# A change to a kernel

A Trainium2 kernel in raw Bass. Each change is traced through the code before it is run; then its result is given, and at the end why.

## The inputs

From the reference program:

~~~python
kernel_name = 'mk_adj_preln_d1_adj_r2_b6136f'
_drawn_inputs = setup_inputs
def setup_inputs(seed: int=0):
    np.random.seed(seed)
    _w = jnp.asarray
    def _rec_inputs():
        import jax
        import jax.numpy as jnp
        _gk = jax.random.key(seed)
        x = 0.0002141 + 1 * jax.random.normal(jax.random.fold_in(_gk, 1), (8192, 64), jnp.float32)
        _w = (1.0 + jnp.arange(8192, dtype=jnp.float32)) ** (-0.5)
        _w = _w / _w.mean()
        _pij = jnp.clip(0.000976562 * _w[:, None] * _w[None, :], 0.0, 1.0)
        _a = jax.random.uniform(jax.random.fold_in(_gk, 2), (8192, 8192)) < _pij
        _a = jnp.logical_or(_a, jnp.eye(8192, dtype=bool))
        _af = _a.astype(jnp.float32)
        _af = _af * jax.random.uniform(jax.random.fold_in(_gk, 3), (8192, 8192), jnp.float32, 0.05, 1)
        adj = _af
        return (x, adj)
    x, adj = _rec_inputs()
    def _L0_gnn_setup():
        import jax, jax.numpy as jnp
        import numpy as np
        N, D = (6144, 64)
        def _ggc(x, adj, W, wih, whh, bih, bhh):
            m = adj @ (x @ W)
            gi = m @ wih.T + bih
            gh = x @ whh.T + bhh
            i_r, i_z, i_n = jnp.split(gi, 3, axis=-1)
            h_r, h_z, h_n = jnp.split(gh, 3, axis=-1)
            r = jax.nn.sigmoid(i_r + h_r)
            z = jax.nn.sigmoid(i_z + h_z)
            n = jnp.tanh(i_n + r * h_n)
            return (1.0 - z) * n + z * x
        key = jax.random.key(seed)
        ks = jax.random.split(key, 8)
        s = 1.0 / np.sqrt(D)
        return {'x': jax.random.normal(ks[0], (N, D), jnp.float32), 'adj': jax.random.uniform(ks[1], (N, N), jnp.float32), 'W1': jax.random.normal(ks[2], (D, D), jnp.float32) * s, 'wih1': jax.random.normal(ks[3], (3 * D, D), jnp.float32) * s, 'whh1': jax.random.normal(ks[4], (3 * D, D), jnp.float32) * s, 'bih1': jnp.zeros((3 * D,), jnp.float32), 'bhh1': jnp.zeros((3 * D,), jnp.float32), 'W2': jax.random.normal(ks[5], (D, D), jnp.float32) * s, 'wih2': jax.random.normal(ks[6], (3 * D, D), jnp.float32) * s, 'whh2': jax.random.normal(ks[7], (3 * D, D), jnp.float32) * s, 'bih2': jnp.zeros((3 * D,), jnp.float32), 'bhh2': jnp.zeros((3 * D,), jnp.float32)}
    _L0_gnn_all = _L0_gnn_setup()
    _L0_gnn_in = {k: v for k, v in _L0_gnn_all.items() if k in ('W1', 'wih1', 'whh1', 'bih1', 'bhh1', 'W2', 'wih2', 'whh2', 'bih2', 'bhh2')}
    del _L0_gnn_all
    return {'x': x, 'adj': adj, 'L0_gnn_W1': _L0_gnn_in['W1'], 'L0_gnn_wih1': _L0_gnn_in['wih1'], 'L0_gnn_whh1': _L0_gnn_in['whh1'], 'L0_gnn_bih1': _L0_gnn_in['bih1'], 'L0_gnn_bhh1': _L0_gnn_in['bhh1'], 'L0_gnn_W2': _L0_gnn_in['W2'], 'L0_gnn_wih2': _L0_gnn_in['wih2'], 'L0_gnn_whh2': _L0_gnn_in['whh2'], 'L0_gnn_bih2': _L0_gnn_in['bih2'], 'L0_gnn_bhh2': _L0_gnn_in['bhh2']}
def setup_inputs(seed=0):
    import zlib
    import numpy as np
    out = dict(_drawn_inputs(seed))
    spreads = {'L0_gnn_bih1': (0.0, 0.328),
     'L0_gnn_bhh1': (0.0, 0.573),
     'L0_gnn_bih2': (0.0, 0.33),
     'L0_gnn_bhh2': (0.0, 0.543)}
    factors = {}
    for name, (base, spread) in spreads.items():
        noise = np.random.default_rng([zlib.crc32(name.encode()), seed]).standard_normal(out[name].shape)
        drawn = base * np.exp(spread * noise) if base else spread * noise
        out[name] = jnp.asarray(drawn.astype(out[name].dtype))
    for name, factor in factors.items():
        out[name] = (out[name] * factor).astype(out[name].dtype)
    return out
~~~

## The kernel

This version passes the check below. Parts that the changes do not touch are left out, as marked.

~~~python
import concourse.bass as bass
from concourse import mybir
from contextlib import ExitStack
def adjacency_gru_two_layers(nc: bass.Bass, adj: bass.AP, x: bass.AP, consts: bass.AP, out: bass.AP):
    fp32, bf16 = mybir.dt.float32, mybir.dt.bfloat16
    ALU, ACT, AX = mybir.AluOpType, mybir.ActivationFunctionType, mybir.AxisListType
    N, D = 8192, 64
    P = 128
    BLK = 512
    NB = N // BLK
    C = BLK // P
    FAR = NB - 2
    RING = FAR // 2
    STAGES = 2
    TILES = NB * NB
    PAIRS = FAR // 2
    Q = 4
    BQ = NB // Q
    EPS = 1e-5
    Y2, Y1 = slice(0, D), slice(D, 2 * D)
    LO, HI = slice(0, D), slice(D, 2 * D)
    WG = [slice(0, 256), slice(256, 512)]
    BIAS = [slice(512, 768), slice(768, 1024)]
    BHH = [slice(1024, 1152), slice(1152, 1280)]
    W = [slice(1280, 1344), slice(1344, 1408)]
    IDENT = slice(1408, 1536)
    ctx = ExitStack()
    with ctx:
        def sb(name, shape, dt=fp32):
            return ctx.enter_context(nc.sbuf_tensor(name, shape, dt))
        def pb(name, shape):
            return ctx.enter_context(nc.psum_tensor(name, shape, fp32))
        def sem(name):
            return ctx.enter_context(nc.semaphore(name))
        cst = sb("cst", [P, 1536])
        eps = sb("eps", [P, 1])
        zeros = sb("zeros", [P, BLK], bf16)
        y = sb("y", [P, NB, C, 2 * D])
        feat = sb("feat", [P, NB, BLK])
        h_tok = sb("h_tok", [P, NB * C, D])
        ring = sb("ring", [P, RING, C, BLK])
        near = sb("near", [P, 2, C, BLK])
        diag = sb("diag", [P, C, BLK])
        stage = sb("stage", [P, STAGES, C, 2 * D])
        cat = sb("cat", [P, BLK])
        m_sum = sb("m_sum", [P, BLK])
        m_up = sb("m_up", [P, BLK])
# ... lines 48 to 53 left out
        h_new = sb("h_new", [P, C, D])
        hT_new = sb("hT_new", [D, BLK])
        y2_new = sb("y2_new", [P, C, D])
        x_blk = sb("x_blk", [P, C, D])
        ln_stat = sb("ln_stat", [P, Q, 3, BQ * C])
        ln_sq = diag[:, :, :].rearrange("p c (k d) -> p (c k) d", d=D)
        acc_low = pb("acc_low", [P, BLK])
        acc_up = pb("acc_up", [P, BLK])
# ... lines 62 to 64 left out
        t_ps = pb("t_ps", [P, BLK])
        y_ps = pb("y_ps", [P, C, D])
        consts_in = sem("consts_in")
        x_in = [sem(f"x_in{k}") for k in range(Q)]
        zeros_set = sem("zeros_set")
        eps_set = sem("eps_set")
        x_squared = sem("x_squared")
        x_centred = sem("x_centred")
        squares_summed = sem("squares_summed")
        std_ready = sem("std_ready")
        h0_ready = sem("h0_ready")
        h0_transposed = sem("h0_transposed")
        h0T_copied = sem("h0T_copied")
        y1_multiplied = sem("y1_multiplied")
        y1_copied = sem("y1_copied")
# ... lines 80 to 83 left out
        tile_done = sem("tile_done")
        up_read = sem("up_read")
        low_read = sem("low_read")
        up_moved = sem("up_moved")
        low_moved = sem("low_moved")
        diag_moved = sem("diag_moved")
        cat_h = sem("cat_h")
        cat_m = sem("cat_m")
        gates_done = sem("gates_done")
# ... lines 93 to 97 left out
        hT_done = sem("hT_done")
        hT_ready = sem("hT_ready")
        h_kept = sem("h_kept")
        y2_done = sem("y2_done")
        y2_new_ready = sem("y2_new_ready")
        y2_ready = sem("y2_ready")
        diag_m2_done = sem("diag_m2_done")
        near_m2_done = sem("near_m2_done")
        diag_m2_moved = sem("diag_m2_moved")
        near_m2_moved = sem("near_m2_moved")
        held_read = sem("held_read")
        x_blk_in = sem("x_blk_in")
        out_ready = sem("out_ready")
        out_written = sem("out_written")
        dve_step = sem("dve_step")
# ... lines 113 to 115 left out
        from_one = {"pool": [h_kept], "pe": [gates_done], "dve": [up_read, low_read, held_read, y2_ready]}
        block = ctx.enter_context(nc.Block())
        def within(v, low, high):
            if isinstance(v, int):
                return v
            return nc.s_assert_within(v, low, high, skip_runtime_bounds_check_because="the branch taken bounds it")
        @block.sync
        def _(sp):
            sp.dma_start(h_tok[:, 0:BQ * C, :], x[:, 0:BQ * C, :]).then_inc(x_in[0], 16)
            sp.dma_start(cst[:, :], consts).then_inc(consts_in, 16)
            for k in range(1, Q):
                part = slice(k * BQ * C, (k + 1) * BQ * C)
                sp.dma_start(h_tok[:, part, :], x[:, part, :]).then_inc(x_in[k], 16)
# ... lines 129 to 161 left out
                def row_b():
                    row = sp.snap(within(j, 0, q))
                    col = sp.snap(within(q - j, 0, q))
                    sp.wait_ge(tile_done, done)
                    sp.sem_inc(sp_passed, 1)
                    sp.dma_start(ring[:, s], adj[row, col]).then_inc(ring_in[s], 16)
# ... lines 168 to 189 left out
        def _(pool):
            def stage_first(s, t, need):
                b = s % STAGES
                if s == NB - 2:
                    g, split = t + 1, NB - 1
                elif s == NB - 1:
                    g, split = t, None
                else:
                    g, split = t + 2 + s, NB - 2 - s
                if split is None or isinstance(t, int):
                    g = g if isinstance(g, int) else pool.snap(g)
                    need()
                    pool.tensor_copy(stage[:, b, :, Y1], y[:, g, :, Y1]).then_inc(stage_ready, 1)
                    return
                with pool.If(t < split):
                    gu = pool.snap(within(g, 0, NB - 1))
                    need()
                    pool.tensor_copy(stage[:, b, :, Y1], y[:, gu, :, Y1]).then_inc(stage_ready, 1)
                with pool.Else():
                    gl = pool.snap(within(g - NB, 0, NB - 1))
                    need()
                    pool.tensor_copy(stage[:, b, :, :], y[:, gl, :, :]).then_inc(stage_ready, 1)
            def stage_again(s, j, need, least=0):
                b = s % STAGES
                if least > s:
                    ga = pool.snap(within(NB - j + s, 0, NB - 1))
                    need()
                    pool.tensor_copy(stage[:, b, :, Y2], y[:, ga, :, Y2]).then_inc(stage_ready, 1)
                    return
                if s >= PAIRS - 1:
                    need()
                    pool.tensor_copy(stage[:, b, :, Y2], y[:, s + 2, :, Y2]).then_inc(stage_ready, 1)
                    return
                with pool.If(j > s):
                    ga = pool.snap(within(NB - j + s, 0, NB - 1))
                    need()
                    pool.tensor_copy(stage[:, b, :, Y2], y[:, ga, :, Y2]).then_inc(stage_ready, 1)
                with pool.Else():
                    need()
                    pool.tensor_copy(stage[:, b, :, Y2], y[:, s + 2, :, Y2]).then_inc(stage_ready, 1)
            def keep_h(row, count):
                at = pool.snap(row * C) if not isinstance(row, int) else row * C
                pool.wait_ge(hT_ready, count)
                pool.sem_inc(pool_passed, 1)
                pool.tensor_copy(feat[LO, row], hT_new[:, :])
                pool.tensor_copy(h_tok[:, bass.ds(at, C), :], h_new[:, :, :]).then_inc(h_kept, 1)
            def cat_hidden(row, count):
                pool.wait_ge(gates_done, count + 1)
                pool.sem_inc(pool_passed, 1)
                pool.tensor_copy(cat[LO, :], feat[LO, row]).then_inc(cat_h, 1)
            for s in from_one["pool"]:
                pool.sem_inc(s, 1)
            pool.memset(eps[:, :], EPS).then_inc(eps_set, 1)
            pool.memset(zeros[:, :], 0.0).then_inc(zeros_set, 1)
            pool.wait_ge(y1_copied, NB)
            for s in range(STAGES):
                stage_first(s, 0, lambda: None)
            with pool.Fori(0, NB) as t:
                for s in range(NB):
                    n = s + STAGES
                    done = pool.snap(NB * t + s + 1)
                    def need():
                        pool.wait_ge(tile_done, done)
                        pool.sem_inc(pool_passed, 1)
                    if n == FAR - 1:
                        pool.wait_ge(y2_ready, t + 1)
# ... lines 256 to 266 left out
            keep_h(NB - 1, NB)
            pool.wait_ge(h_kept, NB + 1)
            cat_hidden(NB - 1, NB)
# ... lines 270 to 272 left out
            with pool.Fori(0, PAIRS) as j:
                for s in range(FAR):
                    n = s + STAGES
                    done = pool.snap(TILES + FAR * j + s + 1)
                    def need():
                        pool.wait_ge(tile_done, done)
                        pool.sem_inc(pool_passed, 1)
                    if n < FAR:
                        if n == FAR - 1:
                            pool.wait_ge(y2_ready, NB + 1)
# ... lines 283 to 290 left out
                    if s == 2:
                        with pool.If(j >= 1):
                            cat_hidden(pool.snap(within(j - 1, 0, PAIRS - 1)), NB + 2 * j)
                    if s == 9:
                        cat_hidden(pool.snap(within(FAR - j, PAIRS, FAR)), NB + 1 + 2 * j)
            first = TILES + FAR * PAIRS
            for s in range(STAGES, PAIRS):
                pool.wait_ge(tile_done, first + s - STAGES + 1)
                pool.tensor_copy(stage[:, s % STAGES, :, Y2], y[:, PAIRS + 2 + s, :, Y2]).then_inc(stage_ready, 1)
                if s == 4:
                    cat_hidden(PAIRS - 1, NB + 2 * PAIRS)
            cat_hidden(PAIRS, NB + 1 + 2 * PAIRS)
        @block.tensor
        def _(pe):
            def halves(acc, st, cols, tile, first=False):
                for c in range(C):
                    half = (LO, HI)[c % 2]
                    last = pe.matmul(acc[half, :], st[:, c, cols], tile[:, c, :], start=first and c < 2, stop=True,
                                     skip_group_check=True)
                return last
            def full(acc, st, tile):
                for c in range(C):
                    last = pe.matmul(acc[:, :], st[:, c, :], tile[:, c, :], start=False, stop=True,
                                     skip_group_check=True)
                return last
            def clear(acc):
                pe.matmul(acc[:, :], zeros[:, 0:P], zeros[:, :], start=True, stop=True)
            def gate_products(layer, count):
                pe.wait_ge(cat_h, count)
                pe.wait_ge(cat_m, count)
                for c in range(C):
                    last = pe.matmul(g_ps[:, c, :], cat[:, c * P:(c + 1) * P], cst[:, WG[layer]], start=True,
                                     stop=True)
                last.then_inc(gates_done, 1)
            def transpose_h(count):
                pe.wait_ge(h_new_ready, count)
                for c in range(C):
                    last = pe.matmul(t_ps[LO, c * P:(c + 1) * P], h_new[:, c, :], cst[:, IDENT], start=True, stop=True)
                last.then_inc(hT_done, 1)
            def new_y2(count):
                pe.wait_ge(hT_ready, count)
                for c in range(C):
                    last = pe.matmul(y_ps[:, c, :], hT_new[:, c * P:(c + 1) * P], cst[LO, W[1]], start=True,
                                     stop=True)
                last.then_inc(y2_done, 1)
            def held_diag(count):
                pe.wait_ge(y2_new_ready, count)
                halves(acc_b, y2_new, slice(0, D), diag, first=True).then_inc(diag_m2_done, 1)
            def held_near(parity):
                halves(acc_a, y2_new, slice(0, D), near[:, parity], first=True).then_inc(near_m2_done, 1)
            for s in from_one["pe"]:
                pe.sem_inc(s, 1)
            pe.wait_ge(consts_in, 16)
            t_banks, y_banks = (t_ps, acc_low), (y_ps, acc_up[:, 0:C * D].rearrange("p (c d) -> p c d", d=D))
            def transpose_h0(b):
                pe.wait_ge(h0_ready, b // BQ + 1)
                for c in range(C):
                    last = pe.matmul(t_banks[b % 2][LO, c * P:(c + 1) * P], h_tok[:, b * C + c, :], cst[:, IDENT], start=True, stop=True)
                last.then_inc(h0_transposed, 1)
            transpose_h0(0)
            for b in range(NB):
                if b + 1 < NB:
                    if b >= 1:
                        pe.wait_ge(h0T_copied, b)
                    transpose_h0(b + 1)
                pe.wait_ge(h0T_copied, b + 1)
                if b >= 2:
                    pe.wait_ge(y1_copied, b - 1)
                for c in range(C):
                    last = pe.matmul(y_banks[b % 2][:, c, :], feat[LO, b, c * P:(c + 1) * P], cst[LO, W[0]],
                                     start=True, stop=True)
                last.then_inc(y1_multiplied, 1)
            pe.wait_ge(zeros_set, 1)
            pe.wait_ge(y1_copied, NB)
            def held_work(q, t, parity, layer_count):
                if q == 0:
                    gate_products(0, layer_count)
                elif q == 4:
                    transpose_h(layer_count)
                elif q == 5:
                    new_y2(layer_count)
                elif q == 6:
                    held_diag(layer_count)
            with pe.Fori(0, NB // 2) as u:
                for parity in range(2):
# ... lines 376 to 404 left out
                    pe.wait_ge(diag_in, 16 * t + 16)
                    pe.wait_ge(held_read, t + 1)
                    halves(acc_a, stage[:, 1], Y1, diag, first=True).then_inc(tile_done, 1)
            for q in (0, 4, 5, 6):
                held_work(q, NB, 0, NB)
            held_near(0)
            def row_products(q, n_items, uses):
                pe.wait_ge(stage_ready, n_items)
                pe.wait_ge(ring_in[q % RING], uses)
            gate_products(1, NB + 1)
            with pe.Fori(0, PAIRS) as j:
# ... lines 416 to 418 left out
                for q in range(FAR):
# ... lines 420 to 427 left out
                    if q == 0:
                        with pe.If(j >= 1):
                            gate_products(1, NB + 2 * j)
                    if q == 6:
                        with pe.If(j >= 1):
                            gate_products(1, NB + 1 + 2 * j)
            pe.wait_ge(up_read, NB + PAIRS + 1)
            clear(acc_up)
            for q in range(PAIRS):
                row_products(q, TILES + FAR * PAIRS + q + 1, 32 * NB + 32 * PAIRS + 16)
                halves(acc_up, stage[:, q % STAGES], Y2, ring[:, q % RING]).then_inc(tile_done, 1)
                if q == 0:
                    gate_products(1, NB + 2 * PAIRS)
                if q == 4:
# ... lines 442 to 444 left out
        def _(act):
            def copy_h0T(b):
                act.wait_ge(h0_transposed, b + 1)
                act.activation(feat[LO, b], (t_ps, acc_low)[b % 2][LO, :], ACT.Copy).then_inc(h0T_copied, 1)
            def copy_y1(b):
                act.wait_ge(y1_multiplied, b + 1)
                src = y_ps if b % 2 == 0 else acc_up[:, 0:C * D].rearrange("p (c d) -> p c d", d=D)
                act.activation(y[:, b, :, Y1], src[:, :, :], ACT.Copy).then_inc(y1_copied, 1)
            act.wait_ge(eps_set, 1)
            for k in range(Q):
                part = slice(k * BQ * C, (k + 1) * BQ * C)
                act.wait_ge(x_centred, k + 1)
                act.activation(ln_sq[:, (k % 2) * BQ * C:(k % 2 + 1) * BQ * C, :], h_tok[:, part, :],
                               ACT.Square).then_inc(x_squared, 1)
                act.wait_ge(squares_summed, k + 1)
                act.activation(ln_stat[:, k, 2, :], ln_stat[:, k, 2, :], ACT.Sqrt, bias=eps[:, :], scale=1.0 / D)\
                    .then_inc(std_ready, 1)
                if k >= 1:
                    for b in range((k - 1) * BQ, k * BQ):
                        copy_h0T(b)
                        copy_y1(b)
            for b in range((Q - 1) * BQ, NB):
                copy_h0T(b)
                copy_y1(b)
            def gate_functions(count):
                act.wait_ge(gates_ready, count)
                act.activation(rz[:, :, :], gates[:, :, 0:2 * D], ACT.Sigmoid).then_inc(rz_ready, 1)
                act.wait_ge(n_pre_ready, count)
                act.activation(n_gate[:, :, :], n_pre[:, :, :], ACT.Tanh).then_inc(n_ready, 1)
            with act.Fori(0, NB) as t:
# ... lines 475 to 479 left out
                gate_functions(t + 1)
                act.wait_ge(h_kept, t + 1)
                act.wait_ge(hT_done, t + 1)
                act.activation(hT_new[:, :], t_ps[LO, :], ACT.Copy).then_inc(hT_ready, 1)
                act.wait_ge(diag_m2_done, t + 1)
                act.activation(m_up[HI, :], acc_b[LO, :], ACT.Copy).then_inc(diag_m2_moved, 1)
                with act.If(t >= 1):
                    act.wait_ge(near_m2_done, t)
                    act.activation(m_diag_up[HI, :], acc_a[LO, :], ACT.Copy).then_inc(near_m2_moved, 1)
            def finish_row(row, count, order):
                at = row * C if isinstance(row, int) else act.snap(row * C)
                act.dma_start(x_blk[:, :, :], x[:, bass.ds(at, C), :]).then_inc(x_blk_in, 16)
                gate_functions(count)
                act.wait_ge(out_ready, order + 1)
                act.dma_start(out[:, bass.ds(at, C), :], h_new[:, :, :]).then_inc(out_written, 16)
            finish_row(NB - 1, NB + 1, 0)
            with act.Fori(0, PAIRS) as j:
                act.wait_ge(tile_done, TILES + FAR * j + FAR)
                act.activation(m_up[HI, :], acc_low[LO, :], ACT.Copy).then_inc(low_moved, 1)
                act.activation(m_diag_up[HI, :], acc_up[LO, :], ACT.Copy).then_inc(up_moved, 1)
                finish_row(act.snap(within(FAR - j, PAIRS, FAR)), NB + 2 + 2 * j, 2 * j + 1)
                finish_row(j, NB + 3 + 2 * j, 2 * j + 2)
            act.wait_ge(tile_done, TILES + FAR * PAIRS + PAIRS)
            act.activation(m_diag_up[HI, :], acc_up[LO, :], ACT.Copy).then_inc(up_moved, 1)
            finish_row(PAIRS, NB + 2 + 2 * PAIRS, 2 * PAIRS + 1)
            act.wait_ge(out_written, 16 * NB)
        @block.vector
        def _(dve):
            class Chain:
                n = 0
            def step(ins):
                Chain.n += 1
                ins.then_inc(dve_step, 1)
                dve.wait_ge(dve_step, Chain.n)
            def new_chain():
                Chain.n = 0
                dve.sem_clear(dve_step)
            for s in from_one["dve"]:
                dve.sem_inc(s, 1)
            for k in range(Q):
                part = h_tok[:, k * BQ * C:(k + 1) * BQ * C, :]
                mean, rstd, var = (ln_stat[:, k, r, :] for r in range(3))
                dve.wait_ge(x_in[k], 16)
                step(dve.tensor_reduce(mean, part, AX.X, ALU.add))
                step(dve.tensor_scalar(mean, mean, 1.0 / D, None, ALU.mult))
                dve.tensor_tensor(part, part, mean.unsqueeze(2).to_broadcast([P, BQ * C, D]), ALU.subtract)\
                    .then_inc(x_centred, 1)
                dve.wait_ge(x_squared, k + 1)
                dve.tensor_reduce(var, ln_sq[:, (k % 2) * BQ * C:(k % 2 + 1) * BQ * C, :], AX.X, ALU.add)\
                    .then_inc(squares_summed, 1)
                dve.wait_ge(std_ready, k + 1)
                step(dve.reciprocal(rstd, var))
                dve.scalar_tensor_tensor(out=part, in0=part, scalar=0.0,
                                         in1=rstd.unsqueeze(2).to_broadcast([P, BQ * C, D]),
                                         op0=ALU.max, op1=ALU.mult).then_inc(h0_ready, 1)
            dve.wait_ge(consts_in, 16)
            for layer in range(2):
                rz_bias = cst[:, BIAS[layer].start:BIAS[layer].start + 2 * D]
                step(dve.tensor_tensor(rz_bias, rz_bias, cst[:, BHH[layer]], ALU.add))
            def new_state(layer, row, count):
                at = row * C if isinstance(row, int) else dve.snap(row * C)
                h = h_tok[:, bass.ds(at, C), :]
                dve.wait_ge(gates_done, count + 1)
                dve.tensor_tensor(gates[:, :, :], g_ps[:, :, :],
                                  cst[:, BIAS[layer]].unsqueeze(1).to_broadcast([P, C, 256]), ALU.add)\
                    .then_inc(gates_ready, 1)
                dve.wait_ge(rz_ready, count)
                step(dve.tensor_tensor(n_pre[:, :, :], rz[:, :, 0:D], gates[:, :, 3 * D:4 * D], ALU.mult))
                dve.tensor_tensor(n_pre[:, :, :], n_pre[:, :, :], gates[:, :, 2 * D:3 * D], ALU.add)\
                    .then_inc(n_pre_ready, 1)
                dve.wait_ge(n_ready, count)
                step(dve.tensor_tensor(h_mix[:, :, :], h, n_gate[:, :, :], ALU.subtract))
                step(dve.tensor_tensor(h_mix[:, :, :], h_mix[:, :, :], rz[:, :, D:2 * D], ALU.mult))
                step(dve.tensor_tensor(h_mix[:, :, :], h_mix[:, :, :], n_gate[:, :, :], ALU.add))
            def add_held(acc, up, moved, count, row):
                dve.wait_ge(moved, count)
                step(dve.tensor_tensor(m_sum[HI, :], acc[HI, :], up[HI, :], ALU.add))
                return dve.tensor_tensor(feat[HI, row], m_sum[HI, :], feat[HI, row], ALU.add)
            with dve.Fori(0, NB) as t:
# ... lines 559 to 572 left out
                dve.wait_ge(h_kept, t + 1)
                dve.tensor_scalar(h_new[:, :, :], h_mix[:, :, :], 0.0, None, ALU.max).then_inc(h_new_ready, 1)
                dve.wait_ge(y2_done, t + 1)
                dve.tensor_copy(y2_new[:, :, :], y_ps[:, :, :]).then_inc(y2_new_ready, 1)
                dve.tensor_copy(y[:, t, :, Y2], y_ps[:, :, :]).then_inc(y2_ready, 1)
# ... lines 578 to 584 left out
            def finish_row(row, count, order):
                dve.wait_ge(cat_m, count)
                new_state(1, row, count)
                if not (isinstance(order, int) and order == 0):
                    dve.wait_ge(out_written, 16 * order)
                dve.wait_ge(x_blk_in, 16 * order + 16)
                ins = dve.scalar_tensor_tensor(out=h_new[:, :, :], in0=h_mix[:, :, :], scalar=0.0,
                                               in1=x_blk[:, :, :], op0=ALU.max, op1=ALU.add)
                ins.then_inc(out_ready, 1)
            new_chain()
            dve.tensor_copy(cat[HI, :], feat[HI, NB - 1]).then_inc(cat_m, 1)
            finish_row(NB - 1, NB + 1, 0)
            with dve.Fori(0, PAIRS) as j:
# ... lines 598 to 602 left out
                dve.sem_inc(dve_passed, 1)
                dve.tensor_tensor(cat[HI, :], m_sum[HI, :], feat[HI, row_a], ALU.add).then_inc(cat_m, 1)
                dve.wait_ge(cat_m, NB + 2 + 2 * j)
                dve.wait_ge(up_moved, NB + 1 + j)
                dve.tensor_tensor(m_sum[HI, :], acc_up[HI, :], m_diag_up[HI, :], ALU.add).then_inc(up_read, 1)
                dve.wait_ge(up_read, NB + 2 + j)
                finish_row(row_a, NB + 2 + 2 * j, 2 * j + 1)
                dve.tensor_tensor(cat[HI, :], m_sum[HI, :], feat[HI, j], ALU.add).then_inc(cat_m, 1)
                finish_row(j, NB + 3 + 2 * j, 2 * j + 2)
            new_chain()
            dve.wait_ge(up_moved, NB + 1 + PAIRS)
            step(dve.tensor_tensor(m_sum[HI, :], acc_up[HI, :], m_diag_up[HI, :], ALU.add))
            dve.tensor_tensor(cat[HI, :], m_sum[HI, :], feat[HI, PAIRS], ALU.add).then_inc(cat_m, 1)
            finish_row(PAIRS, NB + 2 + 2 * PAIRS, 2 * PAIRS + 1)
def kernel(**inputs):
# ... lines 618 to 620 left out
    N, D, P, BLK = 8192, 64, 128, 512
    NB, C = N // BLK, BLK // P
# ... lines 623 to 626 left out
        order = [(i + 2 + s) % NB for s in range(NB)]
        adj_tiles[i] = adj[i][:, order].transpose(1, 3, 2, 0)
    x_tok = np.ascontiguousarray(a["x"].reshape(NB * C, P, D).transpose(1, 0, 2))
    consts = np.zeros((P, 1536), np.float32)
    for layer in range(2):
        name = "L0_gnn_%s" + str(layer + 1)
        whh, wih = a[name % "whh"].T, a[name % "wih"].T
        at = 256 * layer
# ... lines 635 to 638 left out
        at = 512 + 256 * layer
# ... lines 640 to 642 left out
        consts[0:D, 1280 + D * layer:1280 + D * (layer + 1)] = a[name % "W"]
# ... lines 644 to 646 left out
    args = [nc.dram_tensor(k, v.shape, mybir.dt.from_np(v.dtype), kind="ExternalInput").ap() for k, v in arrays.items()]
    args.append(nc.dram_tensor("out_tok", (P, NB * C, D), mybir.dt.float32, kind="ExternalOutput").ap())
# ... lines 649 to 652 left out
~~~

## The check

Each version is built for the chip and then run in the instruction-level simulator with its race detector on. The run must end, and the outputs must be finite and agree with the reference within bounds. A version can fail by a data race, a semaphore race, a deadlock, NaN or inf, wrong values, a read of memory that it has not written, or a refusal by the build. The simulator fills memory that was never written with NaN and refuses most reads of bytes that still belong to an earlier tile.

## Change 1, to the kernel above

~~~diff
--- before.py
+++ after.py
@@ -14,8 +14,7 @@
     STAGES = 2
     TILES = NB * NB
     PAIRS = FAR // 2
-    Q = 4
-    BQ = NB // Q
+    PIECES = [(0, 1), (1, 4), (4, 8), (8, 12), (12, 16)]
     EPS = 1e-5
     Y2, Y1 = slice(0, D), slice(D, 2 * D)
     LO, HI = slice(0, D), slice(D, 2 * D)
@@ -52,20 +51,26 @@
         n_gate = sb("n_gate", [P, C, D])
         h_mix = sb("h_mix", [P, C, D])
         h_new = sb("h_new", [P, C, D])
-        hT_new = sb("hT_new", [D, BLK])
+        hT_pair = sb("hT_pair", [P, 2, C // 2, P])
         y2_new = sb("y2_new", [P, C, D])
         x_blk = sb("x_blk", [P, C, D])
-        ln_stat = sb("ln_stat", [P, Q, 3, BQ * C])
-        ln_sq = diag[:, :, :].rearrange("p c (k d) -> p (c k) d", d=D)
+        ln_stat = sb("ln_stat", [P, 3, NB * C])
+        ln_sq = [buf.rearrange("p c (k d) -> p (c k) d", d=D) for buf in (diag[:, :, :], near[:, 1])]
         acc_low = pb("acc_low", [P, BLK])
         acc_up = pb("acc_up", [P, BLK])
         acc_a = pb("acc_a", [P, BLK])
         acc_b = pb("acc_b", [P, BLK])
         g_ps = pb("g_ps", [P, C, 256])
         t_ps = pb("t_ps", [P, BLK])
-        y_ps = pb("y_ps", [P, C, D])
+        y_ps = pb("y_ps", [P, BLK])
+        def t_part(bank):
+            return bank[:, 0:2 * P].rearrange("p (k n) -> p k n", n=P)
+        def y_parts(t_bank, y_bank):
+            return (y_bank[:, 0:2 * D].rearrange("p (k d) -> p k d", d=D),
+                    t_bank[:, 2 * P:2 * P + 2 * D].rearrange("p (k d) -> p k d", d=D))
+        t_banks, y_banks = (t_ps, acc_low), (y_ps, acc_up)
         consts_in = sem("consts_in")
-        x_in = [sem(f"x_in{k}") for k in range(Q)]
+        x_in = [sem(f"x_in{k}") for k in range(len(PIECES))]
         zeros_set = sem("zeros_set")
         eps_set = sem("eps_set")
         x_squared = sem("x_squared")
@@ -75,6 +80,8 @@
         h0_ready = sem("h0_ready")
         h0_transposed = sem("h0_transposed")
         h0T_copied = sem("h0T_copied")
+        even_kept = sem("even_kept")
+        odd_kept = sem("odd_kept")
         y1_multiplied = sem("y1_multiplied")
         y1_copied = sem("y1_copied")
         ring_in = [sem(f"ring_in{k}") for k in range(RING)]
@@ -113,19 +120,20 @@
         sp_passed = sem("sp_passed")
         pool_passed = sem("pool_passed")
         dve_passed = sem("dve_passed")
-        from_one = {"pool": [h_kept], "pe": [gates_done], "dve": [up_read, low_read, held_read, y2_ready]}
+        from_one = {"pool": [h_kept], "pe": [gates_done], "act": [out_written], "dve": [up_read, low_read, held_read, y2_ready]}
         block = ctx.enter_context(nc.Block())
+        def chunks_of(row, odd):
+            return row.rearrange("p (k o n) -> p k o n", o=2, n=P)[:, :, odd, :]
         def within(v, low, high):
             if isinstance(v, int):
                 return v
             return nc.s_assert_within(v, low, high, skip_runtime_bounds_check_because="the branch taken bounds it")
         @block.sync
         def _(sp):
-            sp.dma_start(h_tok[:, 0:BQ * C, :], x[:, 0:BQ * C, :]).then_inc(x_in[0], 16)
-            sp.dma_start(cst[:, :], consts).then_inc(consts_in, 16)
-            for k in range(1, Q):
-                part = slice(k * BQ * C, (k + 1) * BQ * C)
-                sp.dma_start(h_tok[:, part, :], x[:, part, :]).then_inc(x_in[k], 16)
+            for k, (b0, b1) in enumerate(PIECES):
+                sp.dma_start(h_tok[:, b0 * C:b1 * C, :], x[:, b0 * C:b1 * C, :]).then_inc(x_in[k], 16)
+                if k == 1:
+                    sp.dma_start(cst[:, :], consts).then_inc(consts_in, 16)
             for q in range(RING):
                 sp.dma_start(ring[:, q], adj[0, q]).then_inc(ring_in[q], 16)
             with sp.Fori(0, NB) as t:
@@ -231,7 +239,7 @@
                 at = pool.snap(row * C) if not isinstance(row, int) else row * C
                 pool.wait_ge(hT_ready, count)
                 pool.sem_inc(pool_passed, 1)
-                pool.tensor_copy(feat[LO, row], hT_new[:, :])
+                pool.tensor_copy(chunks_of(feat[LO, row], 0), hT_pair[LO, 0])
                 pool.tensor_copy(h_tok[:, bass.ds(at, C), :], h_new[:, :, :]).then_inc(h_kept, 1)
             def cat_hidden(row, count):
                 pool.wait_ge(gates_done, count + 1)
@@ -241,7 +249,10 @@
                 pool.sem_inc(s, 1)
             pool.memset(eps[:, :], EPS).then_inc(eps_set, 1)
             pool.memset(zeros[:, :], 0.0).then_inc(zeros_set, 1)
-            pool.wait_ge(y1_copied, NB)
+            for b in range(NB):
+                pool.wait_ge(h0T_copied, b + 1)
+                pool.tensor_copy(chunks_of(feat[LO, b], 0), hT_pair[LO, b % 2]).then_inc(even_kept, 1)
+            pool.wait_ge(y1_copied, 2 * NB)
             for s in range(STAGES):
                 stage_first(s, 0, lambda: None)
             with pool.Fori(0, NB) as t:
@@ -252,7 +263,7 @@
                         pool.wait_ge(tile_done, done)
                         pool.sem_inc(pool_passed, 1)
                     if n == FAR - 1:
-                        pool.wait_ge(y2_ready, t + 1)
+                        pool.wait_ge(y2_ready, 2 * t + 1)
                         pool.sem_inc(pool_passed, 1)
                     if n < NB:
                         stage_first(n, t, need)
@@ -264,9 +275,6 @@
                             keep_h(pool.snap(within(t - 1, 0, NB - 2)), t)
                     if s == FAR - 2:
                         cat_hidden(t, t)
-            keep_h(NB - 1, NB)
-            pool.wait_ge(h_kept, NB + 1)
-            cat_hidden(NB - 1, NB)
             pool.wait_ge(tile_done, TILES)
             for s in range(STAGES):
                 pool.tensor_copy(stage[:, s, :, Y2], y[:, s + 2, :, Y2]).then_inc(stage_ready, 1)
@@ -279,7 +287,7 @@
                         pool.sem_inc(pool_passed, 1)
                     if n < FAR:
                         if n == FAR - 1:
-                            pool.wait_ge(y2_ready, NB + 1)
+                            pool.wait_ge(y2_ready, 2 * NB + 1)
                         stage_again(n, j, need)
                     else:
                         with pool.If(j < PAIRS - 1):
@@ -290,15 +298,20 @@
                                 .then_inc(stage_ready, 1)
                     if s == 2:
                         with pool.If(j >= 1):
-                            cat_hidden(pool.snap(within(j - 1, 0, PAIRS - 1)), NB + 2 * j)
+                            cat_hidden(pool.snap(within(j - 1, 0, PAIRS - 1)), NB - 1 + 2 * j)
                     if s == 9:
-                        cat_hidden(pool.snap(within(FAR - j, PAIRS, FAR)), NB + 1 + 2 * j)
+                        with pool.If(j < 1):
+                            keep_h(NB - 1, NB)
+                    if s == 10:
+                        cat_hidden(pool.snap(within(FAR - j, PAIRS, FAR)), NB + 2 * j)
             first = TILES + FAR * PAIRS
             for s in range(STAGES, PAIRS):
                 pool.wait_ge(tile_done, first + s - STAGES + 1)
                 pool.tensor_copy(stage[:, s % STAGES, :, Y2], y[:, PAIRS + 2 + s, :, Y2]).then_inc(stage_ready, 1)
-                if s == 4:
-                    cat_hidden(PAIRS - 1, NB + 2 * PAIRS)
+                if s == 3:
+                    cat_hidden(PAIRS - 1, NB - 1 + 2 * PAIRS)
+                if s == 5:
+                    cat_hidden(NB - 1, NB + 2 * PAIRS)
             cat_hidden(PAIRS, NB + 1 + 2 * PAIRS)
         @block.tensor
         def _(pe):
@@ -322,46 +335,46 @@
                     last = pe.matmul(g_ps[:, c, :], cat[:, c * P:(c + 1) * P], cst[:, WG[layer]], start=True,
                                      stop=True)
                 last.then_inc(gates_done, 1)
+            def transposes(bank, pairs):
+                for k in range(C // 2):
+                    last = pe.transpose(t_part(bank)[:, k, :], pairs(k), cst[:, IDENT])
+                return last
+            def y_products(t_bank, y_bank, hT, w):
+                for k in range(C // 2):
+                    for rows, to in zip((LO, HI), y_parts(t_bank, y_bank)):
+                        last = pe.matmul(to[:, k, :], hT[rows, k, :], cst[rows, w], start=True, stop=True)
+                return last
             def transpose_h(count):
                 pe.wait_ge(h_new_ready, count)
-                for c in range(C):
-                    last = pe.matmul(t_ps[LO, c * P:(c + 1) * P], h_new[:, c, :], cst[:, IDENT], start=True, stop=True)
-                last.then_inc(hT_done, 1)
+                transposes(t_ps, lambda k: h_new[:, 2 * k:2 * k + 2, :].rearrange("p c d -> p (c d)"))\
+                    .then_inc(hT_done, 1)
             def new_y2(count):
                 pe.wait_ge(hT_ready, count)
-                for c in range(C):
-                    last = pe.matmul(y_ps[:, c, :], hT_new[:, c * P:(c + 1) * P], cst[LO, W[1]], start=True,
-                                     stop=True)
-                last.then_inc(y2_done, 1)
+                y_products(t_ps, y_ps, hT_pair[:, 0], W[1]).then_inc(y2_done, 1)
             def held_diag(count):
-                pe.wait_ge(y2_new_ready, count)
+                pe.wait_ge(y2_new_ready, 2 * count)
                 halves(acc_b, y2_new, slice(0, D), diag, first=True).then_inc(diag_m2_done, 1)
             def held_near(parity):
                 halves(acc_a, y2_new, slice(0, D), near[:, parity], first=True).then_inc(near_m2_done, 1)
             for s in from_one["pe"]:
                 pe.sem_inc(s, 1)
             pe.wait_ge(consts_in, 16)
-            t_banks, y_banks = (t_ps, acc_low), (y_ps, acc_up[:, 0:C * D].rearrange("p (c d) -> p c d", d=D))
             def transpose_h0(b):
-                pe.wait_ge(h0_ready, b // BQ + 1)
-                for c in range(C):
-                    last = pe.matmul(t_banks[b % 2][LO, c * P:(c + 1) * P], h_tok[:, b * C + c, :], cst[:, IDENT], start=True, stop=True)
-                last.then_inc(h0_transposed, 1)
+                piece = [b0 for b0, _ in PIECES if b0 <= b]
+                pe.wait_ge(h0_ready, len(piece))
+                at = b * C
+                transposes(t_banks[b % 2], lambda k: h_tok[:, at + 2 * k:at + 2 * k + 2, :].rearrange("p c d -> p (c d)"))\
+                    .then_inc(h0_transposed, 1)
             transpose_h0(0)
             for b in range(NB):
                 if b + 1 < NB:
                     if b >= 1:
-                        pe.wait_ge(h0T_copied, b)
+                        pe.wait_ge(y1_copied, 2 * b)
                     transpose_h0(b + 1)
                 pe.wait_ge(h0T_copied, b + 1)
-                if b >= 2:
-                    pe.wait_ge(y1_copied, b - 1)
-                for c in range(C):
-                    last = pe.matmul(y_banks[b % 2][:, c, :], feat[LO, b, c * P:(c + 1) * P], cst[LO, W[0]],
-                                     start=True, stop=True)
-                last.then_inc(y1_multiplied, 1)
+                y_products(t_banks[b % 2], y_banks[b % 2], hT_pair[:, b % 2], W[0]).then_inc(y1_multiplied, 1)
             pe.wait_ge(zeros_set, 1)
-            pe.wait_ge(y1_copied, NB)
+            pe.wait_ge(y1_copied, 2 * NB)
             def held_work(q, t, parity, layer_count):
                 if q == 0:
                     gate_products(0, layer_count)
@@ -405,13 +418,9 @@
                     pe.wait_ge(diag_in, 16 * t + 16)
                     pe.wait_ge(held_read, t + 1)
                     halves(acc_a, stage[:, 1], Y1, diag, first=True).then_inc(tile_done, 1)
-            for q in (0, 4, 5, 6):
-                held_work(q, NB, 0, NB)
-            held_near(0)
             def row_products(q, n_items, uses):
                 pe.wait_ge(stage_ready, n_items)
                 pe.wait_ge(ring_in[q % RING], uses)
-            gate_products(1, NB + 1)
             with pe.Fori(0, PAIRS) as j:
                 for acc, free in ((acc_up, up_read), (acc_low, low_read)):
                     pe.wait_ge(free, NB + j + 1)
@@ -427,43 +436,57 @@
                             halves(acc_up, stage[:, q % STAGES], Y2, ring[:, q % RING]).then_inc(tile_done, 1)
                     if q == 0:
                         with pe.If(j >= 1):
-                            gate_products(1, NB + 2 * j)
+                            gate_products(1, NB - 1 + 2 * j)
+                        with pe.Else():
+                            gate_products(0, NB)
+                    if q in (4, 5):
+                        with pe.If(j < 1):
+                            held_work(q, NB, 0, NB)
                     if q == 6:
                         with pe.If(j >= 1):
-                            gate_products(1, NB + 1 + 2 * j)
+                            gate_products(1, NB + 2 * j)
+                        with pe.Else():
+                            held_diag(NB)
+                            held_near(0)
             pe.wait_ge(up_read, NB + PAIRS + 1)
             clear(acc_up)
             for q in range(PAIRS):
                 row_products(q, TILES + FAR * PAIRS + q + 1, 32 * NB + 32 * PAIRS + 16)
                 halves(acc_up, stage[:, q % STAGES], Y2, ring[:, q % RING]).then_inc(tile_done, 1)
                 if q == 0:
+                    gate_products(1, NB - 1 + 2 * PAIRS)
+                if q == 3:
                     gate_products(1, NB + 2 * PAIRS)
-                if q == 4:
+                if q == 5:
                     gate_products(1, NB + 1 + 2 * PAIRS)
             gate_products(1, NB + 2 + 2 * PAIRS)
         @block.scalar
         def _(act):
             def copy_h0T(b):
                 act.wait_ge(h0_transposed, b + 1)
-                act.activation(feat[LO, b], (t_ps, acc_low)[b % 2][LO, :], ACT.Copy).then_inc(h0T_copied, 1)
+                if b >= 2:
+                    act.wait_ge(even_kept, b - 1)
+                    act.wait_ge(odd_kept, b - 1)
+                act.activation(hT_pair[:, b % 2], t_part(t_banks[b % 2]), ACT.Copy).then_inc(h0T_copied, 1)
             def copy_y1(b):
                 act.wait_ge(y1_multiplied, b + 1)
-                src = y_ps if b % 2 == 0 else acc_up[:, 0:C * D].rearrange("p (c d) -> p c d", d=D)
-                act.activation(y[:, b, :, Y1], src[:, :, :], ACT.Copy).then_inc(y1_copied, 1)
+                for odd, part in enumerate(y_parts(t_banks[b % 2], y_banks[b % 2])):
+                    act.activation(y[:, b, odd::2, Y1], part, ACT.Copy).then_inc(y1_copied, 1)
+            for s in from_one["act"]:
+                act.sem_inc(s, 1)
             act.wait_ge(eps_set, 1)
-            for k in range(Q):
-                part = slice(k * BQ * C, (k + 1) * BQ * C)
+            for k, (b0, b1) in enumerate(PIECES):
+                part, sq = slice(b0 * C, b1 * C), ln_sq[k % 2]
                 act.wait_ge(x_centred, k + 1)
-                act.activation(ln_sq[:, (k % 2) * BQ * C:(k % 2 + 1) * BQ * C, :], h_tok[:, part, :],
-                               ACT.Square).then_inc(x_squared, 1)
+                act.activation(sq[:, 0:(b1 - b0) * C, :], h_tok[:, part, :], ACT.Square).then_inc(x_squared, 1)
                 act.wait_ge(squares_summed, k + 1)
-                act.activation(ln_stat[:, k, 2, :], ln_stat[:, k, 2, :], ACT.Sqrt, bias=eps[:, :], scale=1.0 / D)\
+                act.activation(ln_stat[:, 2, part], ln_stat[:, 2, part], ACT.Sqrt, bias=eps[:, :], scale=1.0 / D)\
                     .then_inc(std_ready, 1)
                 if k >= 1:
-                    for b in range((k - 1) * BQ, k * BQ):
+                    for b in range(*PIECES[k - 1]):
                         copy_h0T(b)
                         copy_y1(b)
-            for b in range((Q - 1) * BQ, NB):
+            for b in range(*PIECES[-1]):
                 copy_h0T(b)
                 copy_y1(b)
             def gate_functions(count):
@@ -480,7 +503,7 @@
                 gate_functions(t + 1)
                 act.wait_ge(h_kept, t + 1)
                 act.wait_ge(hT_done, t + 1)
-                act.activation(hT_new[:, :], t_ps[LO, :], ACT.Copy).then_inc(hT_ready, 1)
+                act.activation(hT_pair[:, 0], t_part(t_ps), ACT.Copy).then_inc(hT_ready, 1)
                 act.wait_ge(diag_m2_done, t + 1)
                 act.activation(m_up[HI, :], acc_b[LO, :], ACT.Copy).then_inc(diag_m2_moved, 1)
                 with act.If(t >= 1):
@@ -492,17 +515,17 @@
                 gate_functions(count)
                 act.wait_ge(out_ready, order + 1)
                 act.dma_start(out[:, bass.ds(at, C), :], h_new[:, :, :]).then_inc(out_written, 16)
-            finish_row(NB - 1, NB + 1, 0)
             with act.Fori(0, PAIRS) as j:
                 act.wait_ge(tile_done, TILES + FAR * j + FAR)
                 act.activation(m_up[HI, :], acc_low[LO, :], ACT.Copy).then_inc(low_moved, 1)
                 act.activation(m_diag_up[HI, :], acc_up[LO, :], ACT.Copy).then_inc(up_moved, 1)
-                finish_row(act.snap(within(FAR - j, PAIRS, FAR)), NB + 2 + 2 * j, 2 * j + 1)
-                finish_row(j, NB + 3 + 2 * j, 2 * j + 2)
+                finish_row(act.snap(within(FAR - j, PAIRS, FAR)), NB + 1 + 2 * j, 2 * j)
+                finish_row(j, NB + 2 + 2 * j, 2 * j + 1)
+            finish_row(NB - 1, NB + 1 + 2 * PAIRS, 2 * PAIRS)
             act.wait_ge(tile_done, TILES + FAR * PAIRS + PAIRS)
             act.activation(m_diag_up[HI, :], acc_up[LO, :], ACT.Copy).then_inc(up_moved, 1)
             finish_row(PAIRS, NB + 2 + 2 * PAIRS, 2 * PAIRS + 1)
-            act.wait_ge(out_written, 16 * NB)
+            act.wait_ge(out_written, 16 * NB + 1)
         @block.vector
         def _(dve):
             class Chain:
@@ -516,22 +539,31 @@
                 dve.sem_clear(dve_step)
             for s in from_one["dve"]:
                 dve.sem_inc(s, 1)
-            for k in range(Q):
-                part = h_tok[:, k * BQ * C:(k + 1) * BQ * C, :]
-                mean, rstd, var = (ln_stat[:, k, r, :] for r in range(3))
+            def keep_odd(b):
+                dve.wait_ge(h0T_copied, b + 1)
+                dve.tensor_copy(chunks_of(feat[LO, b], 1), hT_pair[HI, b % 2]).then_inc(odd_kept, 1)
+            for k, (b0, b1) in enumerate(PIECES):
+                n, rows = (b1 - b0) * C, slice(b0 * C, b1 * C)
+                part = h_tok[:, rows, :]
+                mean, rstd, var = (ln_stat[:, r, rows] for r in range(3))
                 dve.wait_ge(x_in[k], 16)
                 step(dve.tensor_reduce(mean, part, AX.X, ALU.add))
                 step(dve.tensor_scalar(mean, mean, 1.0 / D, None, ALU.mult))
-                dve.tensor_tensor(part, part, mean.unsqueeze(2).to_broadcast([P, BQ * C, D]), ALU.subtract)\
+                dve.tensor_tensor(part, part, mean.unsqueeze(2).to_broadcast([P, n, D]), ALU.subtract)\
                     .then_inc(x_centred, 1)
+                if k >= 2:
+                    for b in range(*PIECES[k - 2]):
+                        keep_odd(b)
                 dve.wait_ge(x_squared, k + 1)
-                dve.tensor_reduce(var, ln_sq[:, (k % 2) * BQ * C:(k % 2 + 1) * BQ * C, :], AX.X, ALU.add)\
-                    .then_inc(squares_summed, 1)
+                dve.tensor_reduce(var, ln_sq[k % 2][:, 0:n, :], AX.X, ALU.add).then_inc(squares_summed, 1)
                 dve.wait_ge(std_ready, k + 1)
                 step(dve.reciprocal(rstd, var))
                 dve.scalar_tensor_tensor(out=part, in0=part, scalar=0.0,
-                                         in1=rstd.unsqueeze(2).to_broadcast([P, BQ * C, D]),
+                                         in1=rstd.unsqueeze(2).to_broadcast([P, n, D]),
                                          op0=ALU.max, op1=ALU.mult).then_inc(h0_ready, 1)
+            for piece in PIECES[-2:]:
+                for b in range(*piece):
+                    keep_odd(b)
             dve.wait_ge(consts_in, 16)
             for layer in range(2):
                 rz_bias = cst[:, BIAS[layer].start:BIAS[layer].start + 2 * D]
@@ -573,8 +605,11 @@
                 dve.wait_ge(h_kept, t + 1)
                 dve.tensor_scalar(h_new[:, :, :], h_mix[:, :, :], 0.0, None, ALU.max).then_inc(h_new_ready, 1)
                 dve.wait_ge(y2_done, t + 1)
-                dve.tensor_copy(y2_new[:, :, :], y_ps[:, :, :]).then_inc(y2_new_ready, 1)
-                dve.tensor_copy(y[:, t, :, Y2], y_ps[:, :, :]).then_inc(y2_ready, 1)
+                for odd, part in enumerate(y_parts(t_ps, y_ps)):
+                    dve.tensor_copy(y2_new[:, odd::2, :], part).then_inc(y2_new_ready, 1)
+                step(dve.tensor_copy(chunks_of(feat[LO, t], 1), hT_pair[HI, 0]))
+                for odd, part in enumerate(y_parts(t_ps, y_ps)):
+                    dve.tensor_copy(y[:, t, odd::2, Y2], part).then_inc(y2_ready, 1)
                 step(add_held(acc_b, m_up, diag_m2_moved, t + 1, t))
                 with dve.If(t >= 1):
                     add_held(acc_a, m_diag_up, near_m2_moved, t, dve.snap(within(t - 1, 0, NB - 2)))\
@@ -585,15 +620,12 @@
             def finish_row(row, count, order):
                 dve.wait_ge(cat_m, count)
                 new_state(1, row, count)
-                if not (isinstance(order, int) and order == 0):
-                    dve.wait_ge(out_written, 16 * order)
+                dve.wait_ge(out_written, 16 * order + 1)
                 dve.wait_ge(x_blk_in, 16 * order + 16)
                 ins = dve.scalar_tensor_tensor(out=h_new[:, :, :], in0=h_mix[:, :, :], scalar=0.0,
                                                in1=x_blk[:, :, :], op0=ALU.max, op1=ALU.add)
                 ins.then_inc(out_ready, 1)
             new_chain()
-            dve.tensor_copy(cat[HI, :], feat[HI, NB - 1]).then_inc(cat_m, 1)
-            finish_row(NB - 1, NB + 1, 0)
             with dve.Fori(0, PAIRS) as j:
                 new_chain()
                 row_a = dve.snap(within(FAR - j, PAIRS, FAR))
@@ -602,14 +634,15 @@
                 dve.wait_ge(low_read, NB + 2 + j)
                 dve.sem_inc(dve_passed, 1)
                 dve.tensor_tensor(cat[HI, :], m_sum[HI, :], feat[HI, row_a], ALU.add).then_inc(cat_m, 1)
-                dve.wait_ge(cat_m, NB + 2 + 2 * j)
                 dve.wait_ge(up_moved, NB + 1 + j)
                 dve.tensor_tensor(m_sum[HI, :], acc_up[HI, :], m_diag_up[HI, :], ALU.add).then_inc(up_read, 1)
                 dve.wait_ge(up_read, NB + 2 + j)
-                finish_row(row_a, NB + 2 + 2 * j, 2 * j + 1)
+                finish_row(row_a, NB + 1 + 2 * j, 2 * j)
                 dve.tensor_tensor(cat[HI, :], m_sum[HI, :], feat[HI, j], ALU.add).then_inc(cat_m, 1)
-                finish_row(j, NB + 3 + 2 * j, 2 * j + 2)
+                finish_row(j, NB + 2 + 2 * j, 2 * j + 1)
             new_chain()
+            dve.tensor_copy(cat[HI, :], feat[HI, NB - 1]).then_inc(cat_m, 1)
+            finish_row(NB - 1, NB + 1 + 2 * PAIRS, 2 * PAIRS)
             dve.wait_ge(up_moved, NB + 1 + PAIRS)
             step(dve.tensor_tensor(m_sum[HI, :], acc_up[HI, :], m_diag_up[HI, :], ALU.add))
             dve.tensor_tensor(cat[HI, :], m_sum[HI, :], feat[HI, PAIRS], ALU.add).then_inc(cat_m, 1)
@@ -640,7 +673,8 @@
         consts[:, at:at + 3 * D] = a[name % "bih"]
         consts[:, at + 3 * D:at + 4 * D] = a[name % "bhh"][2 * D:]
         consts[:, 1024 + 128 * layer:1024 + 128 * (layer + 1)] = a[name % "bhh"][0:2 * D]
-        consts[0:D, 1280 + D * layer:1280 + D * (layer + 1)] = a[name % "W"]
+        for half in (slice(0, D), slice(D, P)):
+            consts[half, 1280 + D * layer:1280 + D * (layer + 1)] = a[name % "W"]
     consts[:, 1408:1536] = np.eye(P, dtype=np.float32)
     nc = bacc.Bacc("TRN2", target_bir_lowering=False, num_devices=1)
     arrays = {"adj_tiles": adj_tiles, "x_tok": x_tok, "consts": consts}
~~~

### Trace

1. Hunks in order.
- `PIECES` replaces `Q`/`BQ`; `hT_pair` [P,2,2,128] replaces `hT_new`; `ln_stat` is reshaped; `ln_sq` alternates `diag` and `near[:, 1]`.
- `y_ps` becomes a full bank; odd y products land in columns 256:384 of the transpose bank.
- New `even_kept`, `odd_kept`; `out_written` gets an initial 1.
- SP: five x loads, constants after the second.
- Pool: even chunks go to `feat`; `y2_ready` thresholds double; `keep_h(NB - 1)` moves to j=0, s=9; `cat_hidden` counts shift.
- PE: pair transposes, two-row-group y products, row 15's held work moved into j=0, gate counts shifted.
- ACT: pair copies; `finish_row(NB - 1, ...)` moves behind the j loop.
- DVE: `keep_odd`, split y2 copies, row 15 finished later, one `cat_m` wait removed.
- Host: W duplicated on partitions 64..127.

2. Space and shapes. `hT_pair` is 2048 B per partition, as `hT_new` was; `ln_stat` stays 192 floats. PSUM: four accumulators, two banks of `g_ps`, `t_ps` and `y_ps` make 8. The largest piece has 16 rows and `ln_sq` holds 32.

3. Layout. Transposing `h[:, 2k:2k+2, :]` puts chunk 2k on partitions 0..63 and 2k+1 on 64..127. `chunks_of(row, odd)` is [64,2,128], matching `hT_pair[LO/HI, slot]`. `y_parts` gives even chunks in the y bank and odd in the t bank, stored through `odd::2`. Weights for HI exist by the host line. The values line up.

4. Row tiles. `y_products` alternates rows 0..63 and 64..127. The Trainium skill's PSUM page forbids different row tiles in one bank at the same time; here LO writes `y_bank` and HI writes `t_bank`, so they never share one. No product accumulates, so cleared bits do no harm.

5. Prologue banks. Before `transpose_h0(b + 1)` PE waits `y1_copied, 2 * b`, so both copies of blocks 0..b-1 are finished. b=1 needs 2, b=14 needs 28. The products of block b wait for `h0T_copied, b + 1`.

6. Does the prologue deadlock? DVE at k=2 keeps block 0 after `h0T_copied` 1, given by ACT at k=1. ACT at k=2 copies blocks 1..3; block 3 needs `odd_kept` 2, from DVE's k=3 `keep_odd(1)`, which needs only `h0T_copied` 2. PE's look-ahead to block 4 needs `h0_ready` 3, already possible after `std_ready` 3. At k=3 block 6 needs `odd_kept` 5, from DVE's k=4 centring stage. Block 10 needs 9, from the trailing loop. Every link points backwards.

7. `hT_pair` slot 0 in the main loop. ACT overwrites it after `h_kept, t + 1` and `hT_done, t + 1`; the latter follows `h_new_ready`, which DVE issues after the previous odd copy, completed by `step`. That covers pool, PE and DVE readers.

8. `y2` counts. `y2_ready` starts at 1 and gains 2 per row: 2t+1 for t rows, 33 after sixteen. `y2_new_ready` has no initial value and 2*16=32 meets `held_diag(NB)`. These agree.

9. Gate counts. PE j=0, q=0 raises `gates_done` to 17. Pool j=0, s=10 waits 17 and raises `cat_h` to 17. j=1, q=0 waits 17 and gives 18; j=1, q=6 gives 19; j=6 ends at 29. The tail waits 29, 30, 31, 32 at q=0, 3, 5 and the end. Pool's tail waits 30, 31, 32 for rows 6, 15, 7; DVE follows the same order. No cycle: each stage item is produced before the pool hook that waits.

10. Row 15 and `h_new`. DVE's first layer-2 write needs `gates_done` 18, hence `cat_h` 17, which pool issues at s=10, after `keep_h(15)` at s=9. PE's transpose at q=4 is earlier too. Ordered.

11. `out_written`. Waits are 16*order+1, order 0..15, final 257. The DMA page advises a dedicated semaphore starting at 0 and multiples of 16; this one carries an ACT increment of 1. Only that increment can meet the wait for 1, since the first DMA follows `out_ready`. Whether a tool refuses the mixture is not stated.

12. Removed `cat_m` wait on DVE: `m_sum` is read into `cat`, then rewritten by the same engine. This is a write after a read on one FIFO engine, with no fresh result consumed; `finish_row` still waits `cat_m`. A residual risk.

13. Removed ACT `finish_row(NB - 1, NB + 1, 0)` ahead of the j loop. Its waits go with it: `gates_ready` 17, `n_pre_ready` 17 and `out_ready` 1, all coming from DVE after its t=15 iteration. What did they protect? The next ACT writes are
`act.activation(m_up[HI, :], acc_low[LO, :], ...)` and `act.activation(m_diag_up[HI, :], acc_up[LO, :], ...)`, now behind only `tile_done, TILES + FAR * j + FAR`, 270 at j=0.
DVE at t=15 reads those same bytes: `step(add_held(acc_b, m_up, diag_m2_moved, t + 1, t))` and `add_held(acc_a, m_diag_up, near_m2_moved, t, ...)`.

14. Can `tile_done` 270 imply those reads? PE waits `up_read` 17 and `low_read` 17 at j=0, both belonging to the main accumulators, read before row 15's gates. Its held work waits `cat_m` 16, `h_new_ready` 16 and `y2_new_ready` 32; all precede `add_held`. `held_near(0)` waits for nothing after that. Item 13 of the row needs pool's `y2_ready` 33, and DVE raises that immediately before `add_held`. `keep_h` waits ACT's `hT_ready`. The only signal after the second read is `held_read`, and no printed wait in the j loop uses it. Formerly PE's `gate_products(1, NB + 1)` also waited on a later `cat_m`; that is removed too.

15. Later trips are safe: at j=1 ACT has passed `out_ready` 1 and 2. In the first loop ACT's printed `m_up` write follows `diag_m2_done`, behind DVE's next `h_new_ready`. Only the handover to j=0 is open. Timing probably lets DVE read first (several tile products lie between), so the numbers may be right, yet no semaphore orders the pair.

16. Partly left out: DVE lines after the held additions, PE row lines and pool row lines. The printed ACT j loop is complete, and the single wait ahead of its first two writes is on PE.

17. Weighing. Values, banks, counts and progress hold. The `out_written` offset and the `m_sum` rewrite are lesser doubts. The unordered overwrite of `m_up[HI]` and `m_diag_up[HI]` at j=0 is present on every schedule as a missing edge, so a data race report is the forecast.

Verdict before the run: it fails with a data race (chance of passing: 27 in 100).

### Result

The version failed with a data race.

~~~text
RaceCondition: Single-core race (core 0)
WRITE(m_up) without proper synchronization with prior op READ(m_up) which is DVE instruction #363, but this WRITE is only synchronized with DVE instructions through #362.
Prior Instruction I-3079 : DVE TensorTensor wait:S[diag_m2_moved]>=R[DVE_tmp_3019] out=[dt.float32@m_sum_set+32768:[[512, 64], [1, 512]]] in=[dt.float32@acc_b_set+32768:[[512, 64], [1, 512]], dt.float32@m_up_set+32768:[[512, 64], [1, 512]]] op=AluOpType.add  update:S[dve_step]++1
Current Instruction I-2849 : ACT Activation wait:S[tile_done]>=R[Activation_tmp_2846] out=[dt.float32@m_up_set+32768:[[512, 64], [1, 512]]] in=[dt.float32@acc_low_set:[[512, 64], [1, 512]], 0, 1, 0] func=ActivationFunctionType.Copy  update:S[low_moved]++1
~~~

## Trying a fix

Steps 13 and 14 found this. ACT I-2849 is the first j-loop write of `m_up`; DVE I-3079, instruction #363, reads it in the last `add_held(acc_b, m_up, ...)`. Waiting for `held_read` at `NB + 1` covers this read and the `m_diag_up` one.

~~~diff
--- before.py
+++ after.py
@@ -516,4 +516,5 @@
                 act.wait_ge(out_ready, order + 1)
                 act.dma_start(out[:, bass.ds(at, C), :], h_new[:, :, :]).then_inc(out_written, 16)
+            act.wait_ge(held_read, NB + 1)
             with act.Fori(0, PAIRS) as j:
                 act.wait_ge(tile_done, TILES + FAR * j + FAR)
~~~

`held_read` starts at 1, and PE's wait for `t + 1` implies one increment per row, so 17 likely follows row 15's last held addition and both reads. ACT has already given `diag_m2_moved` and `near_m2_moved` for that row, and PE's row 15 work needs nothing from ACT's j loop, so no cycle forms. The left-out increment site, the `m_sum` rewrite and the unusual start of `out_written` remain risks, all judged small. Chance of passing: 86 in 100.

The patched version failed with a data race.

~~~text
RaceCondition: Single-core race (core 0)
WRITE(m_sum) without proper synchronization with prior op READ(m_sum) which is DVE instruction #368, but this WRITE is only synchronized with DVE instructions through #367.
Prior Instruction I-3127 : DVE TensorTensor out=[dt.float32@cat_set+32768:[[512, 64], [1, 512]]] in=[dt.float32@m_sum_set+32768:[[512, 64], [1, 512]], dt.float32@feat_set:R[DVE_tmp_3138][[8192, 64], [1, 512]]] op=AluOpType.add  update:S[cat_m]++1
Current Instruction I-3141 : DVE TensorTensor wait:S[up_moved]>=R[DVE_tmp_3119] out=[dt.float32@m_sum_set+32768:[[512, 64], [1, 512]]] in=[dt.float32@acc_up_set+32768:[[512, 64], [1, 512]], dt.float32@m_diag_up_set+32768:[[512, 64], [1, 512]]] op=AluOpType.add  update:S[up_read]++1
~~~

### A second try, on top of the first

The first fault is gone: the `m_up` write is no longer reported. Another one that it hid now shows, which step 12 passed as a residual risk. DVE #368, I-3127, reads `m_sum` while writing `cat` for `row_a` and raises `cat_m`. DVE I-3141 then overwrites `m_sum`, waiting only for `up_moved`. ACT raises that after `tile_done`, independently of #368, so completion is covered only through #367. Change 1 deleted `dve.wait_ge(cat_m, NB + 2 + 2 * j)`, which supplied the ordering. With row 15 moved behind the loop, `cat_m` stands at `NB + 2 * j` on entry and `NB + 1 + 2 * j` after #368. A wait for that count is needed before the rewrite. The other direct `m_sum` to `cat` reads in layer 2 are followed by such a wait in `finish_row`.

~~~diff
--- before.py
+++ after.py
@@ -636,4 +636,5 @@
                 dve.sem_inc(dve_passed, 1)
                 dve.tensor_tensor(cat[HI, :], m_sum[HI, :], feat[HI, row_a], ALU.add).then_inc(cat_m, 1)
+                dve.wait_ge(cat_m, NB + 1 + 2 * j)
                 dve.wait_ge(up_moved, NB + 1 + j)
                 dve.tensor_tensor(m_sum[HI, :], acc_up[HI, :], m_diag_up[HI, :], ALU.add).then_inc(up_read, 1)
~~~

Each j trip raises `cat_m` twice, so the wait asks for 17, 19, up to 29, each raised by the instruction just issued. It closes the rewrite of `m_sum` and cannot block, since that instruction needs no later event. The same count is awaited again in `finish_row(row_a, ...)`. A further fault in the later trips or the row 15 tail could still be hidden, but the printed counts and buffer uses there line up. Chance of passing: 86 in 100.

The patched version passed the check.

The run confirms both waits together. The first wait alone was run and did not suffice, the second alone was not run, and the patched version was not run on a chip. The patch supplies both missing orders: ACT's loop starts after `held_read` 17, and DVE waits for its `cat` add before rewriting `m_sum`. No run shows that a chip would go wrong on the `m_sum` rewrite, so the second wait is shown to be needed only for the check. The `cat_m` wait could equally follow the one for `up_moved`. The first try guessed where `held_read` is raised, since that line is partly left out.

## Why change 1 failed

A write must be ordered after the last read of the same bytes. Engines synchronise only through semaphores, and the Trainium skill's architecture page calls unsynced access from independent engines a real hazard, so a chip has the first fault's hazard too. Before the change `finish_row(NB - 1, NB + 1, 0)` kept ACT behind DVE's trip 15, and PE's `gate_products(1, NB + 1)` held back the layer-2 `tile_done` counts as well.

For `m_sum` the check asks the same between two instructions of one engine: issue order alone did not satisfy it, and a completion count did.

The trace in hindsight. The forecast was right. Steps 13 and 14 decided the first fault, with the lost ACT waits, 270, and `y2_ready` 33 as the last link.

Step 12 left the removed `cat_m` wait as "A residual risk", and step 17 ranked the `m_sum` rewrite among the "lesser doubts"; both were too mild under this check. The runs turn it into a second fault: with `held_read` in place the check still refused the version, and the patched version, with the wait back at the shifted count, passed. Step 11's doubt about `out_written` is settled for the check only, since the patched version keeps the extra 1.

Step 14's "read before row 15's gates" rests partly on left-out lines, and step 15's "Timing probably" is a guess.

To carry over. When a block is moved behind a loop, list each wait it held and test the first trip's overwrites against the last reads of the preceding loop on other engines. A semaphore raised just before a read does not cover that read. When a wait between a read and an overwrite on one engine is removed, treat it as a fault under this check unless another completion count or an explicit drain covers the read.
